# A change to a kernel

A Trainium2 kernel in raw Bass. Each change is traced through the code before it is run; then its result is given, and at the end why.

## The inputs

The reference program's inputs, by name, type and shape:

~~~text
x: float32 [3125, 32]
src: int32 [100000]
dst: int32 [100000]
edge_attr_3: float32 [100000, 3]
L0_gnn_w: float32 [4, 32, 32]
L0_gnn_fc_w: float32 [1, 64]
L0_gnn_fc_b: float32 [1]
L0_gnn_bias: float32 [32]
L1_gnn_Wq: float32 [32, 32]
L1_gnn_Wk: float32 [32, 32]
L1_gnn_Wv: float32 [32, 32]
L1_gnn_Wo: float32 [32, 32]
L2_gnn_W1: float32 [64, 32, 32]
L2_gnn_R1: float32 [32, 32]
L2_gnn_b1: float32 [32]
L2_gnn_g1: float32 [32]
L2_gnn_be1: float32 [32]
L2_gnn_W2: float32 [64, 32, 32]
L2_gnn_R2: float32 [32, 32]
L2_gnn_b2: float32 [32]
L2_gnn_g2: float32 [32]
L2_gnn_be2: float32 [32]
L2_gnn_W3: float32 [64, 32, 32]
L2_gnn_R3: float32 [32, 32]
L2_gnn_b3: float32 [32]
L2_gnn_g3: float32 [32]
L2_gnn_be3: float32 [32]
L3_gnn_Wq: float32 [4, 32, 32]
L3_gnn_Wk: float32 [4, 32, 32]
L3_gnn_Wv: float32 [4, 32, 32]
L3_gnn_Wout: float32 [32, 32]
~~~

## The kernel

This version passes the check below. Parts that the changes do not touch are left out, as marked.

~~~python
import concourse.bass as bass
from concourse import mybir
from contextlib import ExitStack
FP = mybir.dt.float32
BF = mybir.dt.bfloat16
I32 = mybir.dt.int32
U8 = mybir.dt.uint8
ALU = mybir.AluOpType
ACT = mybir.ActivationFunctionType
AX = mybir.AxisListType
P = 128
NODES = 3125
EDGES = 100000
F = 32
H = 4
NT = (NODES + P - 1) // P
LASTN = NODES - (NT - 1) * P
# ... lines 18 to 25 stand in the diff
NB = G * P
# ... lines 27 to 32 stand in the diff
INV_D8 = 8 ** -0.5
INV_F = F ** -0.5
class Chain:
    def __init__(self, eng, sem):
        self.eng, self.sem, self.n = eng, sem, 0
    def __call__(self, ins):
        ins.then_inc(self.sem, 1)
        self.n += 1
        self.eng.wait_ge(self.sem, self.n)
    def add(self, ins):
        ins.then_inc(self.sem, 1)
# ... lines 44 to 50 stand in the diff
            return ctx.enter_context(nc.sbuf_tensor(name, shape, dt))
        def sem(name):
            return ctx.enter_context(nc.semaphore(name))
        bank = [ctx.enter_context(nc.psum_tensor(f"bank{i}", [P, 512], FP)) for i in range(8)]
        ident = sb("ident", [P, P])
        identb = sb("identb", [P, P], BF)
        iota_i = sb("iota_i", [P, P], I32)
        iota_b = sb("iota_b", [P, P], BF)
# ... lines 59 to 65 stand in the diff
            k = n if dt in (FP, I32) else (n + 1) // 2
            a = work[0:parts, pos_[0]:pos_[0] + k]
            pos_[0] += k
            return a if dt == FP else a.bitcast(dt)
        key_i = [carve(ET, I32, EP) for _ in range(2)]
        key_f = [carve(ET, FP, EP) for _ in range(2)]
        lo_b = [carve(ET, BF, EP) for _ in range(2)]
        hi_b = [carve(ET, BF, EP) for _ in range(2)]
        payload = carve(ET * 4, FP, EP).rearrange("p (t c) -> p t c", c=4)
        tmp_i = carve(ET, I32, EP)
        attr = carve(ET * 3, FP, EP)
# ... lines 77 to 83 left out
        ohlo = [[carve2(EB * P, BF, EP).rearrange("p (j c) -> p j c", c=P) for _ in range(2)] for _ in range(2)]
        ohhi = [[carve2(EB * NT, BF, EP).rearrange("p (j c) -> p j c", c=NT) for _ in range(2)] for _ in range(2)]
        ohloT = [carve2(EB * EP).rearrange("p (j c) -> p j c", c=EP) for _ in range(2)]
        base_sb = [carve2(EB * NT).rearrange("p (j c) -> p j c", c=NT) for _ in range(2)]
        junk = carve2(EB * EP, BF, EP).rearrange("p (j c) -> p j c", c=EP)
        keys_st = [sb(f"keys_st{u}", [EP, EB]) for u in range(2)]
        lo_st = [sb(f"lo_st{u}", [EP, EB], BF) for u in range(2)]
        hi_st = [sb(f"hi_st{u}", [EP, EB], BF) for u in range(2)]
        rank_in = sb("rank_in", [EP, EB])
        picked = carve2(EB * NT, FP, EP).rearrange("p (j c) -> p j c", c=NT)
        baseline = sb("baseline", [EP, EB])
        pos_st = [sb(f"pos_st{u}", [EP, EB], I32) for u in range(2)]
        pay_st = [sb(f"pay_st{u}", [EP, EB, 4]) for u in range(2)]
        srt_st = [sb(f"srt_st{u}", [EP, EB]) for u in range(2)]
        deg = [sb(f"deg{k}", [P, NT]) for k in range(2)]
        nblk = [sb(f"nblk{k}", [P, NT]) for k in range(2)]
        nblk_i = sb("nblk_i", [P, NT], I32)
        start = [sb(f"start{k}", [P, NT]) for k in range(2)]
        start_i = [sb(f"start_i{k}", [P, NT], I32) for k in range(2)]
        last_i = [sb(f"last_i{k}", [P, NT], I32) for k in range(2)]
        tot = sb("tot", [P, NT])
        zero = sb("zero", [P, 512])
        gate_in = sb("gate_in", [16, 1])
        gate_out = sb("gate_out", [16, 1])
# ... lines 108 to 117 stand in the diff
        s_pos = sem("s_pos"); s_sc = [sem(f"s_sc{u}") for u in range(2)]
        hist = [bank[0][:, 0:NT], bank[1][:, 0:NT]]
        look = bank[2][0:EP, 0:EB * NT].rearrange("p (j c) -> p j c", c=NT)
        keyrow = [[bank[3 + 2 * u + j // 4][0:EP, (j % 4) * P:(j % 4) * P + EP] for j in range(EB)] for u in range(2)]
        trb = bank[7][:, :].bitcast(BF)
        x = sb("x", [P, NT, F])
        h = sb("h", [P, NT, F])
        hT = sb("hT", [F, NT * P])
        wide = sb("wide", [P, NT * P])
        comb = sb("comb", [P, G * 32])
        fill0 = comb[:, 0:1024]
        lnm = sb("lnm", [P, NT])
# ... lines 130 to 135 stand in the diff
        pen = sb("pen", [P, G, R])
        same = sb("same", [F, NB], U8)
        idx_st = [sb(f"idx_st{b}", [P, R], I32) for b in range(RING)]
        rows = [sb(f"rows{b}", [P, R * 64]) for b in range(RING)]
        window = [sb(f"window{u}", [P, P]) for u in range(2)]
        spread_q = [sb(f"spread_q{u}", [P, P]) for u in range(2)]
        loc_g = sb("loc_g", [G, P], U8)
        first_i = sb("first_i", [G, 1], I32)
# ... lines 144 to 148 left out
        fill_all = fill[:, :, :].rearrange("p c a -> p (c a)")
        loc = fill_all.bitcast(U8)[:, 0:(G + 2) * P]
# ... lines 151 to 157 left out
        mask = sb("mask", [P, P // R, 16]); mask_i = comb[:, 1024:1024 + 2 * P].bitcast(I32).rearrange("p (b k) -> p b k", b=P // R)
# ... lines 159 to 166 left out
        tab = carve2(NT * 64)
# ... lines 168 to 173 left out
        tsb = [carve2(16 * P).rearrange("p (k b) -> p k b", b=P) for _ in range(2)]
        xb = [carve2(R * P).rearrange("p (j k c) -> p j k c", j=R, c=F) for _ in range(2)]
        m12 = [fill_all[:, u * 2048:(u + 1) * 2048].rearrange("p (j c) -> p j c", j=R) for u in range(2)]
        b12 = sb("b12", [P, R, 16])
        aggS = [sb(f"aggS{u}", [F, P]) for u in range(2)]
        cout = [sb(f"cout{u}", [P, F]) for u in range(2)]
        hats = work[:, 0:G * R * 12].rearrange("p (s d k) -> p s d k", d=3, k=4)
        attr_c = wide[:, 0:3 * G * R].rearrange("p (d g j) -> p d g j", d=3, j=R)
# ... lines 182 to 192 stand in the diff
        s_tp = sem("s_tp"); s_tc = sem("s_tc"); s_tabr = sem("s_tabr"); s_tabw = sem("s_tabw")
        s_stage = sem("s_stage"); s_rows = [sem(f"s_rows{b}") for b in range(RING)]
        s_prod = sem("s_prod"); s_raw = sem("s_raw"); s_scored = sem("s_scored"); s_bmax = sem("s_bmax"); s_dif = sem("s_dif")
        s_exp = sem("s_exp"); s_ev = sem("s_ev"); s_den = sem("s_den"); s_wv = sem("s_wv"); s_part = sem("s_part")
        s_partT = sem("s_partT"); s_penr = sem("s_penr"); s_carry = sem("s_carry"); s_runmax = sem("s_runmax")
        s_dd = sem("s_dd"); s_ww = sem("s_ww"); s_w0 = sem("s_w0"); s_wx = sem("s_wx"); s_wE = sem("s_wE")
        s_den1 = sem("s_den1"); s_denS = sem("s_denS"); s_num1 = sem("s_num1"); s_numS = sem("s_numS")
        s_back = sem("s_back"); s_outst = sem("s_outst"); s_outw = [sem(f"s_outw{u}") for u in range(2)]
        s_comb = sem("s_comb"); s_norm = sem("s_norm"); s_aT = sem("s_aT"); s_aTc = sem("s_aTc"); s_fin = sem("s_fin")
        s_xb = sem("s_xb"); s_b12 = sem("s_b12"); s_m12 = sem("s_m12"); s_tb = sem("s_tb"); s_tsb = sem("s_tsb")
        s_msg = sem("s_msg"); s_agg = sem("s_agg"); s_y = sem("s_y"); s_yc = sem("s_yc"); s_bnv = sem("s_bnv"); s_bns = sem("s_bns")
        s_xT = sem("s_xT"); s_xTp = sem("s_xTp"); s_cw = sem("s_cw"); s_mu = sem("s_mu"); s_leaky = sem("s_leaky"); s_hn = sem("s_hn"); s_xout = sem("s_xout"); s_done = sem("s_done")
        CH = [(c, min(4, NT - c)) for c in range(0, NT, 4)]
        NCH = len(CH)
        ATT = {0: 0, 1: 1, 5: 2}
# ... lines 208 to 222 left out
        def quads(eng, body, first=0):
            for g in range(first, 3):
                body(g, g % 2, g, 0)
            assert (G - 3) % RING == 0 and RING == 4
            with eng.Fori(0, (G - 3) // RING) as i:
                body(RING * i + 3, 1, 3, i)
                for b in range(3):
                    body(RING * i + 4 + b, b % 2, b, i + 1)
        def batches(eng, body):
            body(0, 0)
            body(1, 1)
            with eng.Fori(1, SORTS // 2) as i:
                for u in range(2):
                    body(2 * i + u, u)
# ... lines 237 to 243 stand in the diff
                sp.dma_start(key_i[k][0:EP - 1, :], A[name][0:(EP - 1) * ET].rearrange("(p t) -> p t", t=ET)).then_inc(s_load, 16)
                sp.dma_start(key_i[k][EP - 1:EP, 0:LASTE], A[name][(EP - 1) * ET:EDGES].rearrange("(p t) -> p t", p=1)).then_inc(s_load, 16)
            with nc.allow_non_contiguous_dma(reason="single columns of a few small vectors"):
                W = []
                W.append(sp.dma_start(x[:, 0:NT - 1, :], A["x"][0:(NT - 1) * P, :].rearrange("(t p) f -> p t f", p=P)))
                W.append(sp.dma_start(w0[:, :, :], A["L0_gnn_w"].rearrange("h f o -> f h o")))
                W.append(sp.dma_start(w0cat[:, :], A["L0_gnn_w"].rearrange("h f o -> (h f) o")))
                W.append(sp.dma_start(fcw[:, :, :], A["L0_gnn_fc_w"].rearrange("a (s o) -> a s o", s=2).to_broadcast([F, 2, F])))
                W.append(sp.dma_start(fcb[:, :], A["L0_gnn_fc_b"].rearrange("(a b) -> a b", b=1).to_broadcast([P, 1])))
                W.append(sp.dma_start(bias0[:, :], A["L0_gnn_bias"].rearrange("(a b) -> a b", a=1).to_broadcast([P, F])))
                for i, name in enumerate(("Wk", "Wv", "Wq")):
                    W.append(sp.dma_start(wkvq[:, i * F:(i + 1) * F], A["L1_gnn_" + name]))
                W.append(sp.dma_start(wo[:, :], A["L1_gnn_Wo"]))
                for i, name in enumerate(("Wq", "Wk", "Wv")):
                    W.append(sp.dma_start(w3[:, i, :].rearrange("f (h o) -> f h o", h=H), A["L3_gnn_" + name].rearrange("h f o -> f h o")))
                W.append(sp.dma_start(wout[:, :], A["L3_gnn_Wout"]))
                for i in range(3):
                    W.append(sp.dma_start(cr[:, i, :], A[f"L2_gnn_R{i + 1}"]))
                    for j, name in enumerate(("b", "g", "be")):
                        W.append(sp.dma_start(cb[:, 3 * i + j:3 * i + j + 1], A[f"L2_gnn_{name}{i + 1}"].rearrange("(c a) -> c a", a=1)))
                for ins in W:
                    ins.then_inc(s_w, 16)
                assert len(W) == NW, len(W)
                sp.wait_ge(s_xpad, 1)
                sp.dma_start(x[0:LASTN, NT - 1, :], A["x"][(NT - 1) * P:NODES, :]).then_inc(s_xl, 16)
            sp.dma_start(attr[0:EP - 1, :], A["edge_attr_3"][0:(EP - 1) * ET, :].rearrange("(p t) c -> p (t c)", t=ET)).then_inc(s_load, 16)
            sp.dma_start(attr[EP - 1:EP, 0:LASTE * 3], A["edge_attr_3"][(EP - 1) * ET:EDGES, :].rearrange("(p t) c -> p (t c)", p=1)).then_inc(s_load, 16)
            sp.wait_ge(s_fill, 4)
            sp.dma_start(D["slots0"][0:NB * R, :].rearrange("(g c) a -> g (c a)", g=G), comb[0:G, 0:1024]).then_inc(s_filled, 16)
            sp.dma_start(D["slots1"][0:NB * R, :].rearrange("(g c) a -> g (c a)", g=G), fill[0:G, :, :].rearrange("p c a -> p (c a)")).then_inc(s_filled, 16)
            for k in range(2):
                sp.dma_start(D[f"flags{k}"].rearrange("(g c) a -> g (c a)", g=G), zero[0:G, 0:P]).then_inc(s_filled, 16)
            for u in range(2):
                sp.wait_ge(s_sc[u], (SORTS // 2) * 2 * EB * 16)
            sp.wait_ge(s_flag, 2 * NT * 16)
            def load_groups(k):
                sp.dma_start(flg[:, :], D[f"flags{k}"].rearrange("(g p) a -> g (p a)", p=P)).then_inc(s_slots, 16)
# ... lines 281 to 288 stand in the diff
                sp.wait_ge(s_nid, k + 1)
# ... lines 290 to 297 stand in the diff
            def tables(l):
                sp.wait_ge(s_tabr, l + 1)
                f = TABF[l]
                rowsrc = (tab[:, 0:NT * f].rearrange("p (t c) -> p t c", c=f) if l in (0, 1) else h[:, :, :])
                sp.dma_start(D[f"tab{l}"][0:NT * P, :].rearrange("(t p) c -> p t c", p=P), rowsrc).then_inc(s_tabw, 16)
                sp.dma_start(D[f"tab{l}"][NT * P:NT * P + 1, :], zero[0:1, 0:f]).then_inc(s_tabw, 16)
                if l in QF:
                    q = QF[l]
                    sp.dma_start(D[f"q{l}"][NT * P:, :], zero[:, 0:q]).then_inc(s_tabw, 16)
                    sp.dma_start(D[f"q{l}"][0:NT * P, :].rearrange("(t p) c -> p t c", p=P),
                                 wide[:, 0:NT * q].rearrange("p (t c) -> p t c", c=q)).then_inc(s_tabw, 16)
            def blocks_out(l):
                w = PF[l] + H if l in ATT else F
                src = out_st if l in ATT else cout
                def store(g, u, o):
                    sp.wait_ge(s_outst, l * G + g + 1)
                    sp.dma_start(D[f"blk{l}"].rearrange("(g p) c -> g p c", p=P)[bass.ds(g, 1), :, :].rearrange("a p c -> (a p) c"),
                                 src[u][:, 0:w]).then_inc(s_outw[u], 16)
                def fetch(g, u, o):
                    k = 0 if l == 0 else 1
                    n0 = sp.value_load(D[f"first{k}"].rearrange("(a g) -> a g", a=1)[:, bass.ds(g, 1)], min_val=0, max_val=NODES - 1)
                    if not (isinstance(g, int) and g < 2):
                        sp.wait_ge(s_q, ATT[l] * G + g - 1)
                    sp.dma_start(window[u][:, 0:QF[l]], D[f"q{l}"][bass.ds(n0, P), :]).then_inc(s_win[u], 16)
# ... lines 322 to 340 left out
            for l in range(LAYERS):
                if l < 2:
                    if l:
                        sp.wait_ge(s_done, 1)
                    load_groups(l)
                if l in CONV:
                    if CONV[l]:
                        sp.wait_ge(s_msg, CONV[l] * G)
                    sp.dma_start(cw[:, :, :], A[f"L2_gnn_W{CONV[l] + 1}"].rearrange("(k q) c o -> (q c) k o", q=4)).then_inc(s_cw, 16)
                if l == 5:
                    sp.wait_ge(s_msg, 3 * G)
# ... lines 352 to 357 stand in the diff
            sp.wait_ge(s_xout, 32)
        @block.gpsimd
        def _(pool):
            c = Chain(pool, s_pool)
            c.add(nc.gpsimd.memset(ident[:, :], 0.0))
            c.add(nc.gpsimd.memset(below[:, :], 1.0))
            c.add(nc.gpsimd.memset(above[:, :], 1.0))
            c.add(nc.gpsimd.memset(ones[:, :], 1.0))
            c(nc.gpsimd.iota(iota_i[:, :], pattern=[[1, P]], base=0, channel_multiplier=0))
            nc.gpsimd.affine_select(out=ident[:, :], in_=ident[:, :], compare_op=ALU.not_equal, fill=1.0, base=0,
# ... lines 368 to 385 left out
            pool.wait_ge(s_filled, 64)
            for k in range(2):
                pool.wait_ge(s_start, k + 1)
                for t in range(NT):
                    n = P if t < NT - 1 else LASTN
                    pool.indirect_dma_start(
                        out=D[f"flags{k}"], out_offset=bass.IndirectOffsetOnAxis(ap=start_i[k][0:n, t:t + 1], axis=0),
                        in_=ones[0:n, 0:1], in_offset=None).then_inc(s_flag, 16)
                def scatter(g, u):
                    gates[0] = k * SORTS + g
                    gate((s_pos, k * SORTS + g + 1))
                    for j in range(EB):
                        pool.indirect_dma_start(
                            out=D[f"slots{k}"], out_offset=bass.IndirectOffsetOnAxis(ap=pos_st[u][:, j:j + 1], axis=0),
                            in_=pay_st[u][:, j, :] if k else srt_st[u][:, j:j + 1], in_offset=None).then_inc(s_sc[u], 16)
                batches(pool, scatter)
            for l in range(LAYERS):
                def gather(g, u, b, o):
                    gates[0] = 2 * SORTS + l * G + g
                    need = [(s_stage, l * (G + RING) + g + 1)]
                    if isinstance(g, int) and g == 0:
                        need.append((s_tabw, tabw[l]))
                    gate(*need)
                    f = TABF[l]
                    for r in range(R):
                        pool.indirect_dma_start(
                            out=rows[b][:, r * f:(r + 1) * f], out_offset=None, in_=D[f"tab{l}"],
                            in_offset=bass.IndirectOffsetOnAxis(ap=idx_st[b][:, r:r + 1], axis=0)).then_inc(s_rows[b], 16)
# ... lines 414 to 421 stand in the diff
                        out=comb[:, t * w:(t + 1) * w], out_offset=None, in_=D[f"blk{l}"],
                        in_offset=bass.IndirectOffsetOnAxis(ap=last_i[0 if l == 0 else 1][:, t:t + 1], axis=0)).then_inc(s_comb, 16)
        @block.vector
        def _(dve):
            c = Chain(dve, s_dve)
            v = nc.vector
            for k in range(2):
                v.memset(key_i[k][:, LASTE:], PADKEY).then_inc(s_pad, 1)
            v.memset(attr[:, LASTE * 3:], 0.0).then_inc(s_pad, 1)
            v.memset(fill[:, :, 1:4], 0.0).then_inc(s_fill, 1)
            v.memset(fill[:, :, 0:1], float(DUMMY)).then_inc(s_fill, 1)
            v.memset(fill0, float(DUMMY)).then_inc(s_fill, 1)
            v.memset(zero[:, :], 0.0).then_inc(s_fill, 1)
# ... lines 435 to 443 stand in the diff
            c(v.tensor_copy(part_f[:, :], prt_i[:, :]))
            c(v.tensor_single_scalar(prt_i[:, :], prt_i[:, :], R.bit_length() - 1, op=ALU.arith_shift_right))
            c(v.tensor_copy(prt_f[:, :], prt_i[:, :]))
            c(v.tensor_scalar(mask[:, :, :], mask_i, prt_f[:, 0:1], None, ALU.is_equal))
            def keys(k):
                c.add(v.tensor_copy(key_f[k], key_i[k]))
                c(v.tensor_single_scalar(tmp_i, key_i[k], 127, op=ALU.bitwise_and))
                c(v.tensor_copy(lo_b[k], tmp_i))
                c(v.tensor_single_scalar(tmp_i, key_i[k], 7, op=ALU.arith_shift_right))
                c(v.tensor_copy(hi_b[k], tmp_i))
            def onehots(g, u, k, done):
                v.tensor_tensor(ohlo[k][u], iota_b[0:EP, None, :].to_broadcast([EP, EB, P]),
                                lo_b[k][:, bass.ds(g * EB, EB)].unsqueeze(2).to_broadcast([EP, EB, P]),
                                ALU.is_equal).then_inc(done, 1)
                v.tensor_tensor(ohhi[k][u], iota_b[0:EP, None, 0:NT].to_broadcast([EP, EB, NT]),
                                hi_b[k][:, bass.ds(g * EB, EB)].unsqueeze(2).to_broadcast([EP, EB, NT]),
                                ALU.is_equal).then_inc(done, 1)
            def count(g, u, k):
                if not (isinstance(g, int) and g < 2):
                    dve.wait_ge(s_hist, k * SORTS + g - 1)
                onehots(g, u, k, s_oh)
            def starts(k):
# ... lines 466 to 473 left out
                c(v.tensor_tensor_scan(start[k][:, :], ones[:, 0:NT], tot[:, :], 0.0, ALU.mult, ALU.add))
# ... lines 475 to 489 left out
            def positions(g, u, k):
                n = k * SORTS + g + 1
                dve.wait_ge(s_key, n)
                for j in range(EB):
                    v.scalar_tensor_tensor(junk[:, j, :], keyrow[u][j], keys_st[u][:, j:j + 1],
                                           below[0:EP, 0:EP], ALU.is_equal, ALU.mult,
# ... lines 496 to 500 left out
                if not (k == 0 and isinstance(g, int) and g < 2):
                    dve.wait_ge(s_sc[u], (g - u + k * SORTS) * (EB * 8))
# ... lines 503 to 511 left out
            def sort(k):
# ... lines 513 to 515 left out
                with dve.Fori(1, SORTS // 2) as i:
# ... lines 517 to 520 left out
                positions(SORTS - 1, 1, k)
# ... lines 522 to 531 left out
            dve.wait_ge(s_w, 16 * NW)
            for i in range(2):
                c(v.tensor_tensor(wtmp[:, :, :], w0[:, :, :], fcw[:, i:i + 1, :].to_broadcast([F, H, F]), ALU.mult))
                c(v.tensor_reduce(wa[:, i * H:(i + 1) * H], wtmp[:, :, :], AX.X, ALU.add))
            for i in range(3):
                v.transpose(w3T[:, i, :], w3[:, i, :]).then_inc(s_wT, 1)
            dve.wait_ge(s_wp, 1)
            c.add(v.tensor_scalar(wqk[:, :], bank[3][0:F, 0:P], INV_F, None, ALU.mult))
            v.tensor_scalar(wvo[:, :], bank[3][0:F, P:2 * P], 1.0 / H, None, ALU.mult).then_inc(s_vo, 1)
            c.add(v.tensor_scalar(w0cat[:, :], w0cat[:, :], 1.0 / H, None, ALU.mult))
            c(v.tensor_scalar(wkvq[:, 2 * F:3 * F], wkvq[:, 2 * F:3 * F], INV_D8, None, ALU.mult))
            c(v.tensor_scalar(rcnt[:, :], deg[1][:, :], 1.0, None, ALU.max))
# ... lines 544 to 550 stand in the diff
                v.tensor_scalar(loc_g[:, :], cum[:, :], cum[:, 0:1], None, ALU.subtract).then_inc(s_same, 1)
                dve.wait_ge(s_off, k + 1)
                v.tensor_scalar(first_i[:, :], cum[:, 0:1], bank[3][0:G, 0:1], -1.0, ALU.add, ALU.add).then_inc(s_nid, 1)
                w = 4 if k else 1
                slot = comb[:, 0:G * R * w].rearrange("p (g r c) -> p g r c", r=R, c=w)[:, :, :, 0]
# ... lines 556 to 580 stand in the diff
                c(v.tensor_reduce(lnm[:, :], x[:, :, :], AX.X, ALU.add))
                c(v.tensor_scalar(lnm[:, :], lnm[:, :], 1.0 / F, None, ALU.mult))
                c(v.tensor_tensor(cx, x[:, :, :], lnm[:, :].unsqueeze(2).to_broadcast([P, NT, F]), ALU.subtract))
                c(v.tensor_tensor(sq, cx, cx, ALU.mult))
                c(v.tensor_reduce(lns[:, :], sq, AX.X, ALU.add))
                v.tensor_scalar(lns[:, :], lns[:, :], 1.0 / F, None, ALU.mult).then_inc(s_var, 1)
                dve.wait_ge(s_std, n + 1)
                c(v.reciprocal(lns[:, :], lns[:, :]))
                c(v.tensor_tensor(cx, cx, lns[:, :].unsqueeze(2).to_broadcast([P, NT, F]), ALU.mult))
                v.tensor_scalar(h[:, :, :], cx, 0.0, None, ALU.max).then_inc(s_h, 1)
                dve.wait_ge(s_h, n + 1)
                for i, (t, m) in enumerate(CH):
# ... lines 593 to 595 left out
            def node_tables(l):
                a, f, q, w = ATT[l], TABF[l], QF[l], WAYS[l]
                tb = tab[:, 0:NT * f].rearrange("p (t c) -> p t c", c=f)
                qt = wide[:, 0:NT * q].rearrange("p (t c) -> p t c", c=q)
                if l == 0:
                    c.add(v.tensor_copy(tb[:, :, 0:F], h[:, :, :]))
                for i, (t, m) in enumerate(CH):
# ... lines 603 to 616 left out
            def stage(l, g, b):
                src = idx_a if l in ATT else idx_c
                v.tensor_copy(idx_st[b][:, :], src[:, bass.ds(g, 1), :].rearrange("p a c -> p (a c)")).then_inc(s_stage, 1)
            def place(g, u):
                v.tensor_scalar(spread_q[u][:, :], loc[:, bass.ds(g * P, P)], part_f[:, 0:1], None, ALU.is_equal).then_inc(s_E, 1)
            def attention(l):
                a, f, q, pf = ATT[l], TABF[l], QF[l], PF[l]
                dve.wait_ge(s_tabr, l + 1)
                if l == 5:
                    dve.wait_ge(s_samer, 80)
                c.add(v.memset(loc[:, NB:], 0))
# ... lines 628 to 637 left out
                def products(g, u, b, o):
# ... lines 639 to 643 left out
                    dve.wait_ge(s_q, n)
# ... lines 645 to 767 left out
            def attention_nodes(l):
# ... lines 769 to 771 left out
                cm = comb[:, 0:NT * w].rearrange("p (t c) -> p t c", c=w)
# ... lines 773 to 781 left out
                for i, (t, m) in enumerate(((0, 16), (16, NT - 16))):
# ... lines 783 to 789 left out
            def convolution(l):
# ... lines 791 to 795 left out
                def body(g, u, b, o):
                    n = q * G + g + 1
                    X = rows[b][:, 0:R * F].rearrange("p (j c) -> p j c", c=F)
                    hat = hats[:, bass.ds(g * R, R), :, :]
# ... lines 800 to 826 left out
            def conv_nodes(l):
                q = CONV[l]
                y = wide[0:F, 0:NT * P]
                dve.wait_ge(s_comb, 16 * NT * (l + 1))
                cm = comb[:, 0:NT * F].rearrange("p (t c) -> p t c", c=F)
                v.tensor_tensor(cm, cm, rcnt[:, :].unsqueeze(2).to_broadcast([P, NT, F]), ALU.mult).then_inc(s_yn, 1)
                for i, (t, m) in enumerate(CH):
# ... lines 834 to 839 left out
                mu, var, scale, shift, less_mu = (bn[:, i:i + 1] for i in range(5))
                c(v.scalar_tensor_tensor(y[:, 0:NODES], y[:, 0:NODES], 1.0, hT[:, 0:NODES], ALU.mult, ALU.add, accum_out=mu))
                v.tensor_scalar(less_mu, mu, -1.0 / NODES, None, ALU.mult).then_inc(s_mu, 1)
                dve.wait_ge(s_bns, q + 1)
                c(v.reciprocal(scale, var))
                c(v.tensor_tensor(scale, scale, cb[:, 3 * q + 1:3 * q + 2], ALU.mult))
                c(v.scalar_tensor_tensor(shift, less_mu, scale, cb[:, 3 * q + 2:3 * q + 3], ALU.mult, ALU.add))
                for i, (t, m) in enumerate(((0, 16), (16, NT - 16))):
                    v.tensor_scalar(hT[:, t * P:(t + m) * P], y[:, t * P:(t + m) * P], scale, shift, ALU.mult, ALU.add).then_inc(s_xT, 1)
                for i, (t, m) in enumerate(((0, 16), (16, NT - 16))):
# ... lines 850 to 856 left out
                    dve.wait_ge(s_done, done_of[l])
            for l in range(LAYERS):
                if l < 2:
                    prepare(l)
                if l in (0, 1, 2, 5):
                    layernorm((0, 1, 2, 5).index(l))
                if l == 2:
                    v.memset(bn[:, 4:5], 0.0).then_inc(s_tabr, 1)
# ... lines 865 to 870 stand in the diff
                    conv_nodes(l)
        @block.tensor
        def _(pe):
            mm = nc.tensor.matmul
            pe.wait_ge(s_fill, 4)
            def count(g, u, k):
                pe.wait_ge(s_oh, k * 2 * SORTS + 2 * g + 2)
                for j in range(EB):
# ... lines 879 to 881 left out
            def starts(k):
# ... lines 883 to 885 left out
                mm(bank[3][:, NT:2 * NT], ones[:, :], nblk[k][:, :], start=True, stop=True).then_inc(s_prefix, 1)
                pe.wait_ge(s_start, k + 1)
                mm(hist[k], ident[:, :], start[k][:, :], start=True, stop=True).then_inc(s_acc[k], 1)
            def rank(g, u, k):
                first = isinstance(g, int) and g == 0 and k == 0
                early = isinstance(g, int) and g < 2 and k == 0
                n = k * SORTS + g + 1
# ... lines 893 to 895 left out
                for j in range(EB):
                    last = nc.tensor.transpose(trb[:, j * P:j * P + EP], ohlo[k][u][:, j, :], identb[0:EP, 0:EP])
# ... lines 898 to 902 left out
                for j in range(EB):
                    lo = lo_st[u][:, j:j + 1].to_broadcast([EP, EP])
                    hi = hi_st[u][:, j:j + 1].to_broadcast([EP, EP])
                    mm(keyrow[u][j], lo, identb[0:EP, 0:EP], start=True, stop=False)
                    last = mm(keyrow[u][j], hi, identb[0:EP, 0:EP], start=False, stop=True)
# ... lines 908 to 920 left out
            for k in range(2):
                if k:
                    pe.wait_ge(s_rank, EB * SORTS)
                starts(k)
                batches(pe, lambda g, u: rank(g, u, k))
            tr = nc.tensor.transpose
# ... lines 927 to 929 left out
            pe.wait_ge(s_rank, 2 * EB * SORTS)
            for hh in range(H):
                one = slice(hh * F, (hh + 1) * F)
                mm(bank[3][0:F, hh * F:(hh + 1) * F], w3T[:, 0, one], w3T[:, 1, one], start=True, stop=True)
                last = mm(bank[3][0:F, P + hh * F:P + (hh + 1) * F], w3T[:, 2, one], wout[:, :], start=True, stop=True)
            last.then_inc(s_wp, 1)
            def prepare(k):
                pe.wait_ge(s_prep, k + 1)
# ... lines 938 to 950 stand in the diff
                    if i >= 2:
                        pe.wait_ge(s_hTc, NCH * n + i - 1)
                    for k in range(m):
                        last = tr(bank[4 + i % 2][0:F, k * P:(k + 1) * P], h[:, t + k, :], ident[:, :])
                    last.then_inc(s_hTp, 1)
            def node_tables(l):
                a, w = ATT[l], WAYS[l]
                wt = {0: wa, 1: wkvq, 5: wqk}[l]
                pe.wait_ge(s_hTc, NCH * ((0, 1, 2, 5).index(l) + 1))
                for i, (t, m) in enumerate(CH):
# ... lines 961 to 965 left out
            def attention(l):
                a, pf = ATT[l], PF[l]
                def query(g, u, o):
                    pe.wait_ge(s_win[u], 16 * (a * per(u) + o + 1))
                    pe.wait_ge(s_E, a * (G + 2) + g + 1)
                    mm(bank[4 + u][:, 0:QF[l]], spread_q[u][:, :], window[u][:, 0:QF[l]], start=True, stop=True).then_inc(s_q, 1)
                def inward(g):
# ... lines 973 to 975 left out
                    tr(bank[0][0:pf, 0:P], part[:, 0:pf], ident[:, :])
                    tr(bank[1][0:H, 0:P], stat[:, 0:H], ident[:, :])
                    tr(bank[1][0:H, P:2 * P], stat[:, H:2 * H], ident[:, :]).then_inc(s_partT, 1)
                def outward(g, u):
# ... lines 980 to 989 left out
                    tr(bank[3][:, 0:pf], numS[u][0:pf, :], ident[0:pf, 0:pf])
                    tr(bank[3][:, pf:pf + H], denS[u][:, :], ident[0:H, 0:H]).then_inc(s_back, 1)
# ... lines 992 to 1006 left out
            def attention_nodes(l):
# ... lines 1008 to 1010 left out
                cm = comb[:, 0:NT * w].rearrange("p (t c) -> p t c", c=w)
# ... lines 1012 to 1020 left out
                for i, (t, m) in enumerate(CH):
                    for k in range(m):
                        last = tr(bank[4 + i % 2][0:pf, k * P:(k + 1) * P], cm[:, t + k, 0:pf], ident[:, :])
# ... lines 1024 to 1027 left out
            def convolution(l):
# ... lines 1029 to 1048 left out
                def back(g, u):
# ... lines 1050 to 1054 left out
                    tr(bank[3][:, 0:F], aggS[u][:, :], ident[0:F, 0:F]).then_inc(s_back, 1)
# ... lines 1056 to 1070 left out
            def conv_nodes(l):
                q = CONV[l]
                cm = comb[:, 0:NT * F].rearrange("p (t c) -> p t c", c=F)
                pe.wait_ge(s_yn, q + 1)
                for i, (t, m) in enumerate(CH):
# ... lines 1076 to 1078 left out
                    for k in range(m):
                        last = mm(bank[4 + i % 2][0:F, k * P:(k + 1) * P], cm[:, t + k, :], ident[:, :], start=False, stop=(k == m - 1))
                    last.then_inc(s_y, 1)
                for i, (t, m) in enumerate(((0, 16), (16, NT - 16))):
                    pe.wait_ge(s_xT, 2 * q + i + 1)
                    for k in range(m):
                        last = tr(bank[6 + i][:, k * F:(k + 1) * F], hT[:, (t + k) * P:(t + k + 1) * P], ident[0:F, 0:F])
                    last.then_inc(s_xTp, 1)
            for l in range(LAYERS):
                if l < 2:
                    prepare(l)
                if l in (0, 1, 2, 5):
                    h_transposed((0, 1, 2, 5).index(l))
# ... lines 1092 to 1097 stand in the diff
                    conv_nodes(l)
        @block.scalar
        def _(act):
            def rank(g, u, k):
                n = k * SORTS + g + 1
                if not (isinstance(g, int) and g == 0 and k == 0):
                    act.wait_ge(s_look, n - 1)
                act.wait_ge(s_T, n)
                nc.scalar.activation(ohloT[k], trb.rearrange("p (j c) -> p j c", c=P)[:, :, 0:EP],
# ... lines 1107 to 1112 left out
            cp = nc.scalar.activation
            def layernorm(n):
                act.wait_ge(s_var, n + 1)
                cp(lns[:, :], lns[:, :], ACT.Sqrt, bias=eps[:, 0:1]).then_inc(s_std, 1)
            def attention(l):
                a, pf = ATT[l], PF[l]
                def exps(g):
                    n = a * G + g + 1
                    act.wait_ge(s_dif, n)
                    cp(ex[:, :, :], dif[:, :, :], ACT.Exp).then_inc(s_exp, 1)
                def carries(g):
                    n = a * G + g + 1
                    act.wait_ge(s_dd, 3 * n)
                    cp(ww[:, :, :], dd[:, :, :], ACT.Exp).then_inc(s_ww, 1)
                def spread(g):
                    n = a * G + g + 1
                    act.wait_ge(s_wx, n)
                    cp(wE[0:pf, :], bank[2][0:pf, 0:2 * P], ACT.Copy).then_inc(s_wE, 1)
                def outs(g, u, o):
# ... lines 1132 to 1136 left out
                    cp(out_st[u][:, 0:pf + H], bank[3][:, 0:pf + H], ACT.Copy).then_inc(s_outst, 1)
# ... lines 1138 to 1145 left out
                spread(0)
                body(2, 0, 1)
                body(3, 1, 1)
                with act.Fori(2, (G - 1) // 2) as i:
                    body(2 * i, 0, i)
                    body(2 * i + 1, 1, i)
                body(G - 1, 0, (G - 1) // 2)
                carries(G - 1)
# ... lines 1154 to 1159 stand in the diff
                    act.wait_ge(s_aT, NCH * a + i + 1)
                    cp(aT[i % 2][0:pf, 0:m * P], bank[4 + i % 2][0:pf, 0:m * P], ACT.Copy).then_inc(s_aTc, 1)
            def convolution(l):
                q = CONV[l]
                def body(g, u, o):
                    n = q * G + g + 1
                    act.wait_ge(s_tb, n)
                    if not (isinstance(g, int) and g < 2):
                        act.wait_ge(s_msg, n - 2)
                    view = tsb[u].rearrange("p k n -> p n k")
                    for b in range(4):
                        last = cp(view[:, 32 * b:32 * b + 32, :], bank[4 + b][:, :].rearrange("p (n k) -> p n k", k=16), ACT.Copy)
# ... lines 1172 to 1174 left out
                def outs(g, u, o):
# ... lines 1176 to 1180 left out
                    cp(cout[u][:, :], bank[3][:, 0:F], ACT.Copy).then_inc(s_outst, 1)
# ... lines 1182 to 1191 left out
            def conv_nodes(l):
                q = CONV[l]
                for i, (t, m) in enumerate(CH):
                    act.wait_ge(s_y, NCH * q + i + 1)
                    cp(wide[0:F, t * P:(t + m) * P], bank[4 + i % 2][0:F, 0:m * P], ACT.Identity,
                       bias=cb[:, 3 * q:3 * q + 1]).then_inc(s_yc, 1)
                act.wait_ge(s_mu, q + 1)
                cp(ytmp[:, 0:NODES], wide[0:F, 0:NODES], ACT.Square, bias=bn[:, 4:5], accum_out=bn[:, 1:2]).then_inc(s_bnv, 1)
                act.wait_ge(s_bnv, q + 1)
                cp(bn[:, 1:2], bn[:, 1:2], ACT.Sqrt, bias=eps[0:F, 0:1], scale=1.0 / NODES).then_inc(s_bns, 1)
            for l in range(LAYERS):
                if l in (0, 1, 2, 5):
# ... lines 1204 to 1215 stand in the diff
    "tab4": (DUMMY + 1, F), "tab5": (DUMMY + 1, F),
    "q0": ((NT + 1) * P, H), "q1": ((NT + 1) * P, F), "q5": ((NT + 1) * P, P),
    "blk0": (NB, P + H), "blk1": (NB, F + H), "blk2": (NB, F), "blk3": (NB, F), "blk4": (NB, F), "blk5": (NB, P + H),
}
def kernel(**inputs):
    import numpy as np
    import concourse.bacc as bacc
    from concourse.bass_utils import run_bass_kernel_spmd as run
    nc = bacc.Bacc("TRN2", target_bir_lowering=False, num_devices=1)
    arrays, A = {}, {}
    for n, v in inputs.items():
        a = np.ascontiguousarray(v)
        arrays["in_" + n] = a
        A[n] = nc.dram_tensor("in_" + n, a.shape, mybir.dt.from_np(a.dtype), kind="ExternalInput").ap()
    D = {n: nc.dram_tensor("d_" + n, s, FP, kind="Internal").ap() for n, s in _SCRATCH.items()}
    for k in range(2):
        D[f"same{k}"] = nc.dram_tensor(f"d_same{k}", (NB,), U8, kind="Internal").ap()
        D[f"loc{k}"] = nc.dram_tensor(f"d_loc{k}", (NB,), U8, kind="Internal").ap()
        D[f"first{k}"] = nc.dram_tensor(f"d_first{k}", (G,), I32, kind="Internal").ap()
    o = nc.dram_tensor("out", (NODES, F), FP, kind="ExternalOutput").ap()
    build(nc, A, o, D)
    return run(nc, [arrays], core_ids=[0]).results[0]["out"]
~~~

## The check

Each version is built for the chip and then run in the instruction-level simulator with its race detector on. The run must end, and the outputs must be finite and agree with the reference within bounds. A version can fail by a data race, a semaphore race, a deadlock, NaN or inf, wrong values, a read of memory that it has not written, or a refusal by the build. The simulator fills memory that was never written with NaN and refuses most reads of bytes that still belong to an earlier tile.

## Change 1, to the kernel above

~~~diff
--- before.py
+++ after.py
@@ -18,8 +18,8 @@
 EP = P
 EB = 8
 ET = -(-EDGES // (EP * 2 * EB)) * 2 * EB
+SORTS = ET // EB
 LASTE = EDGES - (EP - 1) * ET
-SORTS = ET // EB
 R = 8
 MAXBLOCKS = (EDGES + R * NODES) // R
 G = (MAXBLOCKS + P - 1) // P
@@ -27,6 +27,7 @@
 RING = 4
 PADKEY = NT * P - 1
 SLOTS = NB * R + P * R
+assert MAXBLOCKS + PADKEY - NODES + -(-(EP * ET - EDGES) // R) <= NB
 DUMMY = NT * P
 BIG = 1.0e30
 EPS = 1e-5
@@ -44,7 +45,7 @@
         self.n += 1
     def sync(self):
         self.eng.wait_ge(self.sem, self.n)
-def build(nc, A, out, D, upto=99):
+def build(nc, A, out, D):
     ctx = ExitStack()
     with ctx:
         def sb(name, shape, dt=FP):
@@ -59,7 +60,6 @@
         below = sb("below", [P, P])
         above = sb("above", [P, P])
         ones = sb("ones", [P, P])
-        onesb = sb("onesb", [P, 1])
         work = sb("work", [P, 11808])
         pos_ = [0]
         def carve(n, dt=FP, parts=P):
@@ -108,10 +108,10 @@
         fill = sb("fill", [P, 1024, 4])
         s_load = sem("s_load"); s_const = sem("s_const"); s_pool = sem("s_pool")
         s_dve = sem("s_dve"); s_gate = sem("s_gate")
-        s_fill = sem("s_fill"); s_filled = sem("s_filled"); s_keys = sem("s_keys")
+        s_fill = sem("s_fill"); s_filled = sem("s_filled");
         s_oh = sem("s_oh"); s_pad = sem("s_pad"); s_hist = sem("s_hist"); s_histall = sem("s_histall")
         s_nblk = sem("s_nblk"); s_prefix = sem("s_prefix"); s_start = sem("s_start")
-        s_base0 = sem("s_base0"); s_flag = sem("s_flag")
+        s_flag = sem("s_flag")
         s_oh2 = sem("s_oh2"); s_T = sem("s_T"); s_ohT = sem("s_ohT"); s_key = sem("s_key")
         s_cp = [sem(f"s_cp{k}") for k in range(2)]; s_acc = [sem(f"s_acc{k}") for k in range(2)]
         s_look = sem("s_look"); s_rank = sem("s_rank"); s_pick = sem("s_pick"); s_bl = sem("s_bl"); s_pay = sem("s_pay")
@@ -130,6 +130,7 @@
         lns = sb("lns", [P, NT])
         rcnt = sb("rcnt", [P, NT])
         eps = sb("eps", [P, 1])
+        less2 = sb("less2", [P, 1])
         idx_a = sb("idx_a", [P, G + RING, R], I32)
         idx_c = sb("idx_c", [P, G + RING, R], I32)
         valid = sb("valid", [P, G, R])
@@ -182,11 +183,11 @@
         ytmp = comb[0:F, 0:NT * P]
         bn = sb("bn", [F, 8])
         NW = 26
-        s_slread = sem("s_slread"); s_yn = sem("s_yn")
+        s_yn = sem("s_yn")
         done_of = {0: 1, 1: 2, 4: 3, 5: 4}
         s_xpad = sem("s_xpad"); s_xl = sem("s_xl")
-        s_w = sem("s_w"); s_sel = sem("s_sel"); s_prep = sem("s_prep"); s_off = sem("s_off"); s_nid = sem("s_nid")
-        s_first = sem("s_first"); s_win = [sem(f"s_win{u}") for u in range(2)]; s_E = sem("s_E"); s_q = sem("s_q"); s_same = sem("s_same"); s_samew = sem("s_samew"); s_samer = sem("s_samer"); s_slots = sem("s_slots")
+        s_w = sem("s_w"); s_prep = sem("s_prep"); s_off = sem("s_off"); s_nid = sem("s_nid")
+        s_win = [sem(f"s_win{u}") for u in range(2)]; s_E = sem("s_E"); s_q = sem("s_q"); s_same = sem("s_same"); s_samew = sem("s_samew"); s_samer = sem("s_samer"); s_slots = sem("s_slots"); s_fslots = sem("s_fslots"); s_clip = sem("s_clip"); s_hats = sem("s_hats")
         s_wT = sem("s_wT"); s_wp = sem("s_wp"); s_vo = sem("s_vo"); s_vod = sem("s_vod")
         s_slT = sem("s_slT"); s_slc = sem("s_slc")
         s_var = sem("s_var"); s_std = sem("s_std"); s_h = sem("s_h"); s_hTp = sem("s_hTp"); s_hTc = sem("s_hTc")
@@ -237,7 +238,6 @@
         block = ctx.enter_context(nc.Block())
         @block.sync
         def _(sp):
-            n = 0
             for k, name in enumerate(("src", "dst")):
                 if k == 0:
                     sp.wait_ge(s_pad, 3)
@@ -281,8 +281,6 @@
                 w = 4 if k else 1
                 sp.dma_start(comb[:, 0:G * R * w].rearrange("p (g c) -> p g c", g=G),
                              D[f"slots{k}"][0:NB * R, :].rearrange("(g p r) a -> p g (r a)", p=P, r=R)).then_inc(s_slots, 16)
-                if k:
-                    sp.dma_start(fill_all[0:G, :], D["slots1"][0:NB * R, :].rearrange("(g c) a -> g (c a)", g=G)).then_inc(s_slots, 16)
                 sp.wait_ge(s_same, 2 * (k + 1))
                 sp.dma_start(D[f"same{k}"].rearrange("(g p) -> g p", p=P), same_g[:, :]).then_inc(s_samew, 16)
                 sp.dma_start(D[f"loc{k}"].rearrange("(g p) -> g p", p=P), loc_g[:, :]).then_inc(s_samew, 16)
@@ -290,8 +288,6 @@
                 sp.dma_start(D[f"first{k}"].rearrange("(g a) -> g a", a=1), first_i[:, :]).then_inc(s_samew, 16)
                 sp.wait_ge(s_samew, 48 * (k + 1))
                 sp.dma_start(same[:, :], D[f"same{k}"].rearrange("(a n) -> a n", a=1).to_broadcast([F, NB])).then_inc(s_samer, 16)
-                if k:
-                    sp.wait_ge(s_slc, 32)
                 load_loc(k)
             def load_loc(k):
                 sp.dma_start(loc[:, 0:NB], D[f"loc{k}"].rearrange("(a n) -> a n", a=1).to_broadcast([P, NB])).then_inc(s_samer, 16)
@@ -352,6 +348,9 @@
                     load_loc(1)
                 tables(l)
                 blocks_out(l)
+                if l == 0:
+                    sp.wait_ge(s_E, G + 2)
+                    sp.dma_start(fill_all[0:G, :], D["slots1"][0:NB * R, :].rearrange("(g c) a -> g (c a)", g=G)).then_inc(s_fslots, 16)
             sp.wait_ge(s_done, LAYERS if LAYERS < 3 else max(2, LAYERS - 2))
             sp.dma_start(out[0:(NT - 1) * P, :].rearrange("(t p) f -> p t f", p=P), x[:, 0:NT - 1, :]).then_inc(s_xout, 16)
             sp.dma_start(out[(NT - 1) * P:NODES, :], x[0:LASTN, NT - 1, :]).then_inc(s_xout, 16)
@@ -414,8 +413,6 @@
                 quads(pool, gather)
                 pool.wait_ge(s_outw[0], 16 * (G // 2 + 1) * (l + 1))
                 pool.wait_ge(s_outw[1], 16 * (G // 2) * (l + 1))
-                if l == 1:
-                    pool.wait_ge(s_slread, 1)
                 w = PF[l] + H if l in ATT else F
                 for t in range(NT):
                     pool.indirect_dma_start(
@@ -435,9 +432,10 @@
             dve.wait_ge(s_const, 8)
             c.add(v.tensor_copy(identb[:, :], ident[:, :]))
             c.add(v.tensor_copy(iota_b[:, :], iota_i[:, :]))
-            c(v.memset(onesb[:, :], 1.0))
+            c.sync()
             v.memset(x[:, NT - 1, :], 0.0).then_inc(s_xpad, 1)
             c.add(v.memset(eps[:, :], EPS))
+            c.add(v.memset(less2[:, :], -2.0))
             c.add(v.memset(idx_a[:, G:, :], 0))
             c(v.memset(idx_c[:, G:, :], 0))
             c.add(v.tensor_single_scalar(sel[:, :, :], sel_i[:, :, :], 0.0, op=ALU.is_equal))
@@ -544,7 +542,7 @@
             c(v.reciprocal(rcnt[:, :], rcnt[:, :]))
             dve.wait_ge(s_xl, 16)
             def prepare(k):
-                dve.wait_ge(s_slots, 32 if k == 0 else 80)
+                dve.wait_ge(s_slots, 32 * (k + 1))
                 c(v.tensor_tensor_scan(cum[:, :], ones[0:G, :], flg[:, :], 0.0, ALU.mult, ALU.add))
                 v.tensor_copy(starts_g[:, :], cum[:, P - 1:P]).then_inc(s_prep, 1)
                 v.tensor_scalar(same_g[:, :], flg[:, :], -1.0, 1.0, ALU.mult, ALU.add).then_inc(s_same, 1)
@@ -556,25 +554,25 @@
                 c.add(v.tensor_copy(idx_a[:, 0:G, 0:R], slot))
                 c(v.tensor_scalar(valid[:, :, :], slot, float(DUMMY), None, ALU.is_lt))
                 c(v.tensor_scalar(pen[:, :, :], valid[:, :, :], -1.0, BIG, ALU.add, ALU.mult))
-                if k:
-                    for n, (j, fld) in enumerate((j, fld) for j in range(R) for fld in range(4)):
-                        dve.wait_ge(s_slT, n + 1)
-                        dst = idx_c[:, 0:G, j] if fld == 0 else attr_c[:, fld - 1, :, j]
-                        v.tensor_copy(dst, bank[4 + n % 2][:, 0:G]).then_inc(s_slc, 1)
-                    dve.wait_ge(s_slc, 32)
-                    flat = wide[:, 0:3 * G * R]
-                    c(v.tensor_scalar(flat, flat, 3.0, 0.0, ALU.mult, ALU.max))
-                    c(v.tensor_scalar(flat, flat, 3.0, None, ALU.min))
-                    line = comb[:, 0:G * R]
+                dve.wait_ge(s_samer, 32 * (k + 1))
+            def conv_slots():
+                for n, (j, fld) in enumerate((j, fld) for j in range(R) for fld in range(4)):
+                    dve.wait_ge(s_slT, n + 1)
+                    dst = idx_c[:, 0:G, j] if fld == 0 else attr_c[:, fld - 1, :, j]
+                    v.tensor_copy(dst, bank[4 + n % 2][:, 0:G]).then_inc(s_slc, 1)
+                dve.wait_ge(s_slc, 32)
+                flat = wide[:, 0:3 * G * R]
+                c(v.tensor_scalar(flat, flat, 3.0, 0.0, ALU.mult, ALU.max))
+                v.tensor_scalar(flat, flat, 3.0, None, ALU.min).then_inc(s_clip, 1)
+                dve.wait_ge(s_clip, 1)
+                for kk in (1, 2):
                     for d in range(3):
                         a = wide[:, d * G * R:(d + 1) * G * R]
-                        for kk in range(4):
-                            c(v.tensor_scalar(line, a, -1.0, 1.0 + kk, ALU.mult, ALU.add))
-                            c(v.scalar_tensor_tensor(hats[:, :, d, kk], a, 1.0 - kk, line, ALU.add, ALU.min))
-                    hf = work[:, 0:G * R * 12]
-                    v.tensor_scalar(hf, hf, 0.0, None, ALU.max).then_inc(s_slread, 1)
-                    dve.wait_ge(s_slread, 1)
-                dve.wait_ge(s_samer, 32 * (k + 1))
+                        line = tab[:, 0:G * R]
+                        c(v.tensor_scalar(line, a, -1.0, 1.0 + kk, ALU.mult, ALU.add))
+                        c(v.scalar_tensor_tensor(line, a, 1.0 - kk, line, ALU.add, ALU.min))
+                        c(v.tensor_scalar(hats[:, :, d, kk], line, 0.0, None, ALU.max))
+                dve.wait_ge(s_hats, 2)
             def layernorm(n):
                 cx = comb[:, 0:NT * F].rearrange("p (t f) -> p t f", f=F)
                 sq = wide[:, 0:NT * F].rearrange("p (t f) -> p t f", f=F)
@@ -865,6 +863,8 @@
                 if l in ATT:
                     node_tables(l)
                     attention(l)
+                    if l == 0:
+                        conv_slots()
                     attention_nodes(l)
                 else:
                     convolution(l)
@@ -938,13 +938,14 @@
                 if k == 0:
                     pe.wait_ge(s_vo, 1)
                 mm(bank[3][0:G, 0:1], above[0:G, 0:G], starts_g[:, :], start=True, stop=True).then_inc(s_off, 1)
-                if k:
-                    pe.wait_ge(s_slots, 80)
-                    for n, (j, fld) in enumerate((j, fld) for j in range(R) for fld in range(4)):
-                        if n >= 2:
-                            pe.wait_ge(s_slc, n - 1)
-                        view = fill_all[0:G, j * 512:(j + 1) * 512].rearrange("g (s c) -> g s c", c=4)
-                        tr(bank[4 + n % 2][:, 0:G], view[:, :, fld], ident[0:G, 0:G]).then_inc(s_slT, 1)
+            def conv_slots():
+                pe.wait_ge(s_fslots, 16)
+                for n, (j, fld) in enumerate((j, fld) for j in range(R) for fld in range(4)):
+                    if n >= 2:
+                        pe.wait_ge(s_slc, n - 1)
+                    view = fill_all[0:G, j * 512:(j + 1) * 512].rearrange("g (s c) -> g s c", c=4)
+                    tr(bank[4 + n % 2][:, 0:G], view[:, :, fld], ident[0:G, 0:G]).then_inc(s_slT, 1)
+                pe.wait_ge(s_slc, 32)
             def h_transposed(n):
                 pe.wait_ge(s_h, n + 1)
                 for i, (t, m) in enumerate(CH):
@@ -1092,6 +1093,8 @@
                 if l in ATT:
                     node_tables(l)
                     attention(l)
+                    if l == 0:
+                        conv_slots()
                     attention_nodes(l)
                 else:
                     convolution(l)
@@ -1154,6 +1157,11 @@
                 outs(G - 2, 1, (G - 2) // 2)
                 spread(G - 1)
                 outs(G - 1, 0, (G - 1) // 2)
+            def conv_slots():
+                act.wait_ge(s_clip, 1)
+                src = wide[:, 0:3 * G * R].rearrange("p (d s) -> p s d", d=3)
+                cp(hats[:, :, :, 0], src, ACT.Relu, bias=ones[:, 0:1], scale=-1.0).then_inc(s_hats, 1)
+                cp(hats[:, :, :, 3], src, ACT.Relu, bias=less2[:, 0:1]).then_inc(s_hats, 1)
             def attention_nodes(l):
                 a, pf = ATT[l], PF[l]
                 for i, (t, m) in enumerate(CH):
@@ -1204,12 +1212,13 @@
                     layernorm((0, 1, 2, 5).index(l))
                 if l in ATT:
                     attention(l)
+                    if l == 0:
+                        conv_slots()
                     attention_nodes(l)
                 else:
                     convolution(l)
                     conv_nodes(l)
 LAYERS = 6
-_NAMES = ["x", "src", "dst", "edge_attr_3"]
 _SCRATCH = {
     "slots0": (SLOTS, 1), "slots1": (SLOTS, 4), "flags0": (NB, 1), "flags1": (NB, 1),
     "tab0": (DUMMY + 1, 36), "tab1": (DUMMY + 1, 64), "tab2": (DUMMY + 1, F), "tab3": (DUMMY + 1, F),
~~~

### Trace

1. Hunks in order.
- `SORTS` moves above `LASTE`.
- A new `assert` on `NB`.
- `upto` and `onesb` are dropped.
- `s_keys`, `s_base0`, `s_slread`, `s_sel`, `s_first` go; `s_fslots`, `s_clip`, `s_hats` and the buffer `less2` come.
- SP: `n = 0` goes. The load of `slots1` into `fill_all` leaves `load_groups` together with the wait on `s_slc`, and returns after `blocks_out(0)` behind `s_E`, on `s_fslots`.
- Pool loses its wait on `s_slread`.
- DVE: `c.sync()` replaces a memset, `less2` is set, the `s_slots` wait becomes `32 * (k + 1)`. A new `conv_slots` touches banks 4 and 5, `idx_c`, `wide`, `tab`, `hats`, and is called after `attention(0)`.
- PE: the 32 transposes move to `conv_slots`, with waits on `s_fslots` and `s_slc`.
- ACT: two `Relu` activations write `hats` columns 0 and 3.
- `_NAMES` goes.

2. Constants. `ET` = ceil(100000/2048)·16 = 784. `MAXBLOCKS` = 125000/8 = 15625, `G` = 123, `NB` = 15744. The assert: 15625 + (3199 − 3125) + ceil(352/8) = 15625 + 74 + 44 = 15743 ≤ 15744, true. `hats` needs 123·8·12 = 11808 words, equal to `work`. `line` needs 984 of the 1600 words of `tab`. The moved DMA carries 125952·4/123 = 4096 words a row, the width of `fill_all`. SBUF trades one `[P, 1]` buffer for another, and the semaphores fall by two.

3. Removed names. The printed uses of `s_slread` (pool wait, DVE increment and wait) and of `onesb` all go in the diff. No printed line uses `s_keys`, `s_base0`, `s_sel`, `s_first`, `upto` or `_NAMES`. The left-out lines cannot be searched for them.

4. `s_slots`. `load_groups(k)` now issues two DMAs on it for each k: 32 after k = 0, 64 after k = 1. DVE waits for 32 and 64, the full counts. The second pair is issued only after `sp.wait_ge(s_done, 1)`, so the wait for 32 cannot be met by them. PE's wait for 80 has gone with its block.

5. Does the new DMA into `fill_all` overwrite `loc` while it is read? `loc` is bytes 0 to 15999 of `fill_all`, read by `place`, which increments `s_E`. PE's `pe.wait_ge(s_E, a * (G + 2) + g + 1)` fixes the count at G + 2 = 125 per attention layer. `sp.wait_ge(s_E, G + 2)` is therefore the last `place` of layer 0, and DVE waited for the earlier `load_loc(0)` by `s_samer` ≥ 32. Layer 1's places come after `conv_slots`, so only layer 0 can meet the wait. `slots1` in DRAM is complete since SP's waits on `s_sc`.

6. The dropped `sp.wait_ge(s_slc, 32)` guarded `load_loc(1)` against the transposes reading `fill_all`. `load_groups(1)` stands behind `s_done` ≥ 1. `done_of[0]` is 1 and the wait on `s_done` is printed in the DVE block at the end of a layer; the increment itself is left out. DVE runs `attention_nodes(0)` after `conv_slots`, where it waited for `s_slT` = 32, the completion of the last transpose. The guard is replaced by that chain. `attention(1)` repeats `memset(loc[:, NB:], 0)`, so the tail that the DMA overwrote is restored.

7. Banks 4 and 5 on entry. `query` writes `bank[4 + u]`, consumed after `dve.wait_ge(s_q, n)` in `products`. Could transpose n = 0 land while group 122 is still read? PE waits for `s_fslots` ≥ 16. SP issues that DMA after `blocks_out(0)`, whose `store` waits for `s_outst` ≥ g + 1; the pool's waits of 62 + 61 stores confirm that all 123 are issued. `s_outst` = 123 is ACT's copy of the last group's result out of bank 3, which derives from that group's products. The banks are free by then.

8. The transpose loop. n = 0 and 1 write banks 4 and 5 with no `s_slc` wait. n = 2 waits for `s_slc` ≥ 1, the copy of n = 0 from bank 4. n = 17 waits for 16, the copy of n = 15 from bank 5. n = 31 waits for 30, the copy of n = 29. DVE waits for `s_slT` ≥ n + 1 each time. On exit, `pe.wait_ge(s_slc, 32)` holds back the transposes of `attention_nodes(0)` into the same banks, and ACT reads those only after `s_aT`.

9. `wide` and `tab` are rewritten earlier than before. Both were sources of `tables(0)` DMAs on `s_tabw`. The pool's first gather waits for `(s_tabw, tabw[l])`, and every stored block depends on gathered rows, so the chain of step 7 covers these reads. The 24 `attr_c` copies fill all 2952 words of `flat` before `dve.wait_ge(s_slc, 32)`. `line` is written before it is read, each instruction through `c`. What else `carve2` places near `tab` is in left-out lines. The next writers, `sq` in `layernorm(1)` and `node_tables(1)`, follow `dve.wait_ge(s_hats, 2)`.

10. `work` as `hats`. It held keys, payload and `attr`, all used by the sorts before layer 0. The old code wrote `hats` in `prepare(1)` and needed it through `attention(1)` and `attention_nodes(1)`, so the attention code leaves `work` alone, and the earlier write survives to layer 2.

11. Two engines write `hats` at once. After `s_clip` = 1, ACT writes words 12s + 4d + 0 and 12s + 4d + 3, DVE writes 12s + 4d + 1 and + 2. For s = 0, d = 0: ACT words 0 and 3, DVE words 1 and 2. No byte is shared, and the two ACT instructions are disjoint from each other too. Both engines only read `wide`. How finely the detector resolves strided writes, the Trainium skill does not say. All four columns are written, and DVE's reads in `convolution` come after its chain and `s_hats` = 2.

12. Values, with a clipped to [0, 3]. Column 0 was max(0, min(a + 1, 1 − a)) = relu(1 − a), matching `scale=-1.0`, bias 1. Column 3 was max(0, min(a − 2, 4 − a)); a ≤ 3 gives a − 2 ≤ 4 − a, hence relu(a − 2), matching `less2`. `src` as `p s d` pairs with `hats[:, :, :, k]`, both [128, 984, 3] fp32 in SBUF. Columns 1 and 2 keep their formula. `less2` is completed by the later `c(v.memset(idx_c[:, G:, :], 0))` and reaches ACT through `s_clip`.

13. The dropped pool wait stood between `line` in `comb` and the layer 1 gathers, which the pool's waits on `s_outw` hold back too; `line` now lives in `tab`, and `conv_slots` does not touch `comb` while the layer 0 gathers fill it.

14. Cycles. `s_E` and `s_outst` come from `attention(0)`, before `conv_slots` on each engine; then `s_fslots`, `s_slT`, `s_slc`, `s_clip`, `s_hats` run forward, and `s_done` follows. Each wait has its producer upstream.

15. Weighing. No printed line yields a fault. The riskiest new access is the DMA over `loc`, closed by `sp.wait_ge(s_E, G + 2)`, with bank reuse closed by `pe.wait_ge(s_slc, 32)`. What remains is the interleaved but disjoint writing of `hats` and a removed name in an unprinted line. The version is expected to pass.

Verdict before the run: it passes the check (chance of passing: 72 in 100).

### Result

The version passed the check.

## Why change 1 passed

A near version deadlocked:

~~~text
DeadlockException: Deadlock detected!
simulate(): machine quiescent with 23 timeline(s) still parked — deadlock:
  core 0 I-1657: parked on SemWait { wait: SyncWait { sync_type: semaphore, id: 131, ant_name: Some("s_slread"), wait_mode: sem_ge_imm, wait_value: Some(1), wait_reg: None }, receive_overhead_ns: 8 }
  core 0 I-451: parked on SemWait { wait: SyncWait { sync_type: semaphore, id: 163, ant_name: Some("s_tabr"), wait_mode: sem_ge_imm, wait_value: Some(3), wait_reg: None }, receive_overhead_ns: 0 }
[cut]
~~~

From that version to this one:

~~~diff
--- before.py
+++ after.py
@@ -184,5 +184,5 @@
         bn = sb("bn", [F, 8])
         NW = 26
-        s_slread = sem("s_slread"); s_yn = sem("s_yn")
+        s_yn = sem("s_yn")
         done_of = {0: 1, 1: 2, 4: 3, 5: 4}
         s_xpad = sem("s_xpad"); s_xl = sem("s_xl")
@@ -414,6 +414,4 @@
                 pool.wait_ge(s_outw[0], 16 * (G // 2 + 1) * (l + 1))
                 pool.wait_ge(s_outw[1], 16 * (G // 2) * (l + 1))
-                if l == 1:
-                    pool.wait_ge(s_slread, 1)
                 w = PF[l] + H if l in ATT else F
                 for t in range(NT):
~~~

The change deletes the only printed increment of `s_slread`, the DVE line `v.tensor_scalar(hf, hf, 0.0, None, ALU.max).then_inc(s_slread, 1)`. Every wait on that semaphore must go with it or be re-sourced. This rule comes from the code and the message.

The near version kept the semaphore and the pool's `if l == 1: pool.wait_ge(s_slread, 1)`. Its message shows I-1657 parked on `s_slread` ≥ 1, a value that nothing raises. The pool therefore never issues the layer 1 gathers into `comb` that increment `s_comb`. I-451, parked on `s_tabr` ≥ 3, is likely `sp.wait_ge(s_tabr, l + 1)` in `tables(2)`, whose increment DVE issues only after finishing layer 1.

Removing the wait leaves nothing unguarded. In the passing kernel it stood between `line = comb[:, 0:G * R]` and those gathers, but the pool's waits on `s_outw` ahead of it already held them back until DVE was past `prepare(1)`. Now `line = tab[:, 0:G * R]`, and `conv_slots` does not touch `comb`. The remaining reads of `comb` in `prepare(1)` precede `attention(1)` on DVE, and the pool's waits on `s_outw` need that layer's stored blocks.

The moved DMA into `fill_all` stands behind `sp.wait_ge(s_E, G + 2)`, which is 125. Banks 4 and 5 are released by `pe.wait_ge(s_slc, 32)`. The interleaved ACT and DVE writes to `hats` share no byte; on a chip this is not run.

The trace in hindsight. Steps 3 and 13 decided the point that the near run exposes: the wait and the increment of `s_slread` leave together, and `line` has moved out of `comb`. Steps 5 and 8 closed the new DMA and the bank reuse.

Several steps rested on left-out lines: step 5 (125 places per layer, inferred from PE's wait), step 6 (the increment of `s_done`), step 7 (the order inside `blocks_out` and `products`), step 9 (where `carve2` puts `tab`) and step 10 (that attention leaves `work` alone).

The result settles both doubts of step 15 for the simulator: no removed name stopped the build, and the detector accepted the disjoint strided writes to `hats`.

To carry over. When a block of raw Bass code is moved or rewritten and a `then_inc` disappears with it, list every `wait_ge` on that semaphore on all engines. Remove or re-source each one, or correct its count where other increments of the semaphore remain, and for a removed one name the buffer it protected to confirm that the buffer no longer needs it.
